# A change to a kernel

A Trainium2 kernel in raw Bass. Each change is traced through the code before it is run; then its result is given, and at the end why.

## The inputs

The reference program's inputs, by name, type and shape:

~~~text
x: float32 [8, 256, 256]
ctx_1024: float32 [8, 256, 256]
mask_BxS2_if1: int32 [8, 256]
mask_Bx1xS2_ik0: int32 [8, 1, 256]
g_xattn: float32 [4]
g_ffn: float32 [4]
L0_xattn_Wq: float32 [256, 256]
L0_xattn_Wk: float32 [256, 256]
L0_xattn_Wv: float32 [256, 256]
L0_xattn_Wcq: float32 [256, 256]
L0_xattn_Wck: float32 [256, 256]
L0_xattn_Wcv: float32 [256, 256]
L0_xattn_gamma: float32 [256]
L0_xattn_beta: float32 [256]
L0_xattn_W1: float32 [256, 256]
L0_xattn_b1: float32 [256]
L0_ffn_router_W: float32 [256, 15]
L0_ffn_router_b: float32 [15]
L0_ffn_sW1: float32 [256, 256]
L0_ffn_sb1: float32 [256]
L0_ffn_sW2: float32 [256, 256]
L0_ffn_sb2: float32 [256]
L0_ffn_eW1: float32 [15, 256, 256]
L0_ffn_eb1: float32 [15, 256]
L0_ffn_eW2: float32 [15, 256, 256]
L0_ffn_eb2: float32 [15, 256]
L1_xattn_Wq: float32 [256, 256]
L1_xattn_bq: float32 [256]
L1_xattn_Wk: float32 [256, 256]
L1_xattn_bk: float32 [256]
L1_xattn_Wv: float32 [256, 256]
L1_xattn_bv: float32 [256]
L1_xattn_Wo: float32 [256, 256]
L1_xattn_bo: float32 [256]
L1_ffn_gate_w: float32 [8, 256]
L1_ffn_expert_gate: float32 [8, 704, 256]
L1_ffn_expert_up: float32 [8, 704, 256]
L1_ffn_expert_down: float32 [8, 256, 704]
L1_ffn_shared_gate: float32 [704, 256]
L1_ffn_shared_up: float32 [704, 256]
L1_ffn_shared_down: float32 [256, 704]
L2_xattn_Wq: float32 [256, 256]
L2_xattn_bq: float32 [256]
L2_xattn_Wk: float32 [256, 256]
L2_xattn_bk: float32 [256]
L2_xattn_Wv: float32 [256, 256]
L2_xattn_bv: float32 [256]
L2_xattn_Wo: float32 [256, 256]
L2_xattn_bo: float32 [256]
L2_ffn_ln_gamma: float32 [256]
L2_ffn_ln_beta: float32 [256]
L2_ffn_Wr: float32 [8, 256]
L2_ffn_W12: float32 [8, 2048, 256]
L2_ffn_W3: float32 [8, 256, 1024]
L3_xattn_ln_gamma: float32 [256]
L3_xattn_ln_beta: float32 [256]
L3_xattn_w_q: float32 [256, 1024]
L3_xattn_w_kv: float32 [256, 2048]
L3_xattn_w_out: float32 [1024, 256]
L3_xattn_b_out: float32 [256]
L3_xattn_gate: float32 [1]
L3_ffn_shared_up: float32 [1, 256, 1024]
L3_ffn_shared_down: float32 [1, 1024, 256]
L3_ffn_routed_up: float32 [8, 256, 1024]
L3_ffn_routed_down: float32 [8, 1024, 256]
L3_ffn_router_w: float32 [256, 8]
~~~

## The kernel

This version passes the check below. Parts that the changes do not touch are left out, as marked.

~~~python
from contextlib import ExitStack
import numpy as np
import concourse.bass as bass
from concourse import mybir
from concourse.alu_op_type import AluOpType as ALU
F32 = mybir.dt.float32
F32R = mybir.dt.float32r
BF16 = mybir.dt.bfloat16
I32 = mybir.dt.int32
ACT = mybir.ActivationFunctionType
AX = mybir.AxisListType
P = 128
B = 8
S = 256
D = 256
N = B * S
T = N // P
KC = D // P
TB = S // P
# ... lines 20 to 22 left out
BIG = 3.0e38
# ... lines 24 to 32 left out
    for lo, end in zip(edges, edges[1:]):
# ... lines 34 to 43 left out
    for _ in range(3):
# ... lines 45 to 59 left out
        v.tensor_scalar(dst[:, t, :], src[:, t, :], st["mv"][:, t, 0:1], st["rstd"][:, t:t + 1],
                        ALU.subtract, ALU.mult)
    v.drain()
def mm3(pe, out, lhs, rhs, first, last, **kw):
    pe.matmul(out, lhs[0], rhs[0], start=first, stop=False, **kw)
    pe.matmul(out, lhs[0], rhs[1], start=False, stop=False, **kw)
    return pe.matmul(out, lhs[1], rhs[0], start=False, stop=last, **kw)
class Alloc:
    def __init__(self, nc, ctx, name):
        self.nc, self.ctx, self.name, self.sems = nc, ctx, name, []
        ctx.callback(self.close)
    def close(self):
        if self.sems:
            self.nc.clear_and_free_semaphores(self.sems)
            self.nc.all_engine_barrier()
    def sb(self, name, shape, dt=F32):
        return self.ctx.enter_context(self.nc.sbuf_tensor(f"{self.name}_{name}", shape, dt))
    def ps(self, name, shape, dt=F32):
        return self.ctx.enter_context(self.nc.psum_tensor(f"{self.name}_{name}", shape, dt))
    def sem(self, name):
        self.sems.append(self.nc.alloc_semaphore(f"{self.name}_{name}"))
        return self.sems[-1]
def moe_phase(nc, G, name, layer, E, K, FC, glu, func, shared, w_dram, rw_dram, rb_dram=None,
              biases=False, renorm=False, eps_sum=0.0, cap=None, clip=None, inner_norm=None, add_input=False,
              jobs=()):
# ... lines 85 to 97 left out
    NS = max(FC, 8) if JT == 4 else FC
# ... lines 99 to 105 left out
    x, ident = G["x"], G["ident"]
    tg = G["tanh_g"][:, 4 + layer:5 + layer]
    with ExitStack() as ctx:
        A = Alloc(nc, ctx, name)
        sb, ps, sem = A.sb, A.ps, A.sem
# ... lines 111 to 117 left out
            nT = R.sb("nT", [P, 2, KC, 512])
            bn, mv = R.sb("bn", [P, T, 6]), R.sb("mv", [P, T, 2])
            rstd, nb, tmp = (R.sb(n, [P, T]) for n in ("rstd", "nb", "tmp"))
# ... lines 121 to 127 left out
            cnt, cnti = R.sb("cnt", [P, E]), R.sb("cnti", [P, E], I32)
# ... lines 129 to 144 left out
            shifted, exped, mask_ready, rank_ready, rows_out = (R.sem(s) for s in ("shifted", "exped", "mask_ready", "rank_ready", "rows_out"))
# ... lines 146 to 194 left out
                    def _(pool):
                        pool.wait_ge(loaded, 16 * n_loads)
                        for q in range(QT):
                            pool.wait_ge(scaled, q + 1)
                            blk4 = n_all[:, 4 * q:4 * q + 4, :]
                            pool.tensor_tensor(blk4, blk4, gb[:, 1, :].rearrange("p (o d) -> p o d", o=1).broadcast_to([P, 4, D]),
                                               ALU.add).then_inc(n_ready, 1)
# ... lines 202 to 376 left out
            xT = [[M.sb(f"xT{h}{q}", [P, KC, BS], F32R) for q in range(2)] for h in ("hi", "lo")]
            act_sb = [M.sb(f"act{q}", [P, BS]) for q in range(RG)]
            h_f = [M.sb(f"h_f{q}", [P, BS]) for q in range(RG)] if glu else act_sb
            hh = [[M.sb(f"h{h}{q}", [P, BS], F32R) for q in range(RG)] for h in ("hi", "lo")]
# ... lines 381 to 704 left out
    cs = np.stack([np.cos(f), -np.sin(f), np.sin(f)], 1).astype(np.float32).reshape(TB, P, 3, 8).transpose(1, 0, 2, 3)
# ... lines 706 to 717 left out
        A = Alloc(nc, ctx, "set")
        loaded = A.sem("loaded")
        before = A.sb("before", [P, P])
# ... lines 721 to 723 left out
            def _(sp):
                sp.dma_start(G["x"][:, :, :], I["x"].rearrange("b (t p) d -> p (b t) d", p=P)).then_inc(loaded, 16)
                for q, name in enumerate(("g_xattn", "g_ffn")):
                    sp.dma_start(g8[:, 4 * q:4 * q + 4], I[name].rearrange("(a n) -> a n", a=1).broadcast_to([P, 4])).then_inc(loaded, 16)
                for name in ("ident", "below_e", "iota_e", "iota_b"):
                    sp.dma_start(G[name].ap(), I[name]).then_inc(loaded, 16)
                sp.dma_start(before[:, :], I["before"]).then_inc(loaded, 16)
                sp.wait_ge(loaded, 16 * 8)
            @block.vector
            def _(v):
                v.memset(G["ones_bf"][:, :], 1.0)
                v.wait_ge(loaded, 16 * 8)
                v.tensor_copy(G["before_bf"][:, :], before[:, :])
            @block.scalar
            def _(act):
                act.wait_ge(loaded, 16 * 8)
                act.activation(G["tanh_g"][:, :], g8[:, :], ACT.Tanh)
                act.activation(G["identr"][:, :], G["ident"][:, :], ACT.Copy)
def globals_of(nc, A):
    G = {
        "x": A.sb("x", [P, T, D]),
        "ident": A.sb("ident", [P, P]),
        "identr": A.sb("identr", [P, P], F32R),
        "before_bf": A.sb("before_bf", [P, P], BF16),
        "ones_bf": A.sb("ones_bf", [P, P], BF16),
# ... lines 749 to 751 left out
        "bn": A.sb("bn", [P, T, 6]),
        "tanh_g": A.sb("tanh_g", [P, 8]),
        "rows_x": nc.dram_tensor("rows_x", [XROWS, D], F32).ap(),
        "ctxT": [nc.dram_tensor(f"ctxT_{h}", [B, P, KC, S], F32).ap() for h in ("hi", "lo")],
        "rows_y": nc.dram_tensor("rows_y", [XROWS, D], F32).ap(),
    }
    return G
def final_phase(nc, G, out):
    with ExitStack() as ctx:
        A = Alloc(nc, ctx, "fin")
        stored = A.sem("stored")
        with nc.Block() as block:
            @block.sync
            def _(sp):
                sp.dma_start(out.rearrange("b (t p) d -> p (b t) d", p=P), G["x"][:, :, :]).then_inc(stored, 16)
                sp.wait_ge(stored, 16)
def moe_layer(nc, G, I, layer, jobs=()):
# ... lines 769 to 781 left out
def pack_chunks(ups, down, b1=None, b2=None):
    e, _, f = ups[0].shape
# ... lines 784 to 789 left out
    if b1 is not None:
        parts.append(b1.reshape(e, fc, P, 1))
        parts.append(np.broadcast_to(b2.reshape(e, fc, 1, P), (e, fc, P, P)))
    return np.ascontiguousarray(np.concatenate(parts, 3))
def lay_out(inp):
    a = {k: np.asarray(v) for k, v in inp.items()}
# ... lines 796 to 814 stand in the diff
    out["moe_w0"] = pack_chunks([cat(a["L0_ffn_sW1"], a["L0_ffn_eW1"])], cat(a["L0_ffn_sW2"], a["L0_ffn_eW2"]),
                                cat(a["L0_ffn_sb1"], a["L0_ffn_eb1"]), cat(a["L0_ffn_sb2"], a["L0_ffn_eb2"]))
    out["moe_w1"] = pack_chunks([tr(cat(a["L1_ffn_shared_gate"], a["L1_ffn_expert_gate"])), tr(cat(a["L1_ffn_shared_up"], a["L1_ffn_expert_up"]))],
                                tr(cat(a["L1_ffn_shared_down"], a["L1_ffn_expert_down"])))
    out["rw1"] = np.ascontiguousarray(tr(a["L1_ffn_gate_w"]))
    w12 = tr(a["L2_ffn_W12"])
# ... lines 821 to 824 left out
def stats_all(v, src, bn, st, nmean, rstd):
# ... lines 826 to 832 left out
    v.tensor_scalar(nmean, st["mv"][:, :, 0], -1.0, None, ALU.mult)
    rsqrt(v, rstd, st["mv"][:, :, 1], st["tmp"][:, :], 1e-5)
def load_split(nc, name, jobs, st_cols, loads=None, vector_first=None, scalar_first=None, pool_work=None):
    with ExitStack() as ctx:
        A = Alloc(nc, ctx, name)
        NR = 4
        raw = [A.sb(f"raw{q}", [P, st_cols]) for q in range(NR)]
        came = [A.sem(f"came{q}") for q in range(NR)]
        hi_done, lo_done = A.sem("hi_done"), A.sem("lo_done")
        with nc.Block() as block:
            @block.sync
            def _(sp):
                if loads:
                    loads(sp)
                for n, (src, hi, lo) in enumerate(jobs):
                    if n >= NR:
                        sp.wait_ge(lo_done, n - NR + 1)
                    sp.dma_start(raw[n % NR][:, 0:src.shape[1]], src).then_inc(came[n % NR], 16)
            @block.scalar
            def _(act):
                if scalar_first:
                    scalar_first(act)
                for n, (src, hi, lo) in enumerate(jobs):
                    act.wait_ge(came[n % NR], 16 * (n // NR + 1))
                    act.activation(hi, raw[n % NR][:, 0:src.shape[1]], ACT.Copy).then_inc(hi_done, 1)
            @block.vector
            def _(v):
                if vector_first:
                    vector_first(v)
                for n, (src, hi, lo) in enumerate(jobs):
                    v.wait_ge(hi_done, n + 1)
                    v.tensor_tensor(lo, raw[n % NR][:, 0:src.shape[1]], hi.bitcast(F32), ALU.subtract).then_inc(lo_done, 1)
            if pool_work:
                @block.gpsimd
# ... lines 867 to 873 stand in the diff
    for n in ("q", "k", "v"):
        for k in range(KC):
            for c in range(0, HD, 512):
                e = min(c + 512, HD)
                jobs.append((weights[n][k * P:(k + 1) * P, c:e], w[n][0][:, k, c:e], w[n][1][:, k, c:e]))
# ... lines 879 to 881 left out
def heads_phase(nc, G, I, name, layer, dh, weights, w, mask=None, rotary=False, inner=None, biases=None, gate=None):
    H = 16
    small = dh == 16
    GH = 4 if small else 2
    NGR = H // GH
    OC = NGR
    LEAD = 3
    scale = 1.0 / float(np.sqrt(dh))
    HD = H * dh
    if small:
        ROUNDS = [(3, "nT", 0), (4, "q", 0), (5, "k", 0), (8, "v", 0), (9, "qT", 0), (10, "kT", 0), (11, "qT", 1), (12, "kT", 1),
                  (13, "qT", 2), (14, "kT", 2), (15, "qT", 3), (15, "kT", 3)]
        OWN = []
    else:
        ROUNDS = [(4, "nT", 0), (5, "nT", 1), (6, "qT", 0), (7, "kT", 0), (8, "qT", 1), (9, "kT", 1), (10, "V0", 0), (10, "qT", 2),
# ... lines 897 to 902 left out
    with ExitStack() as ctx:
        A = Alloc(nc, ctx, name)
        sb, ps, sem = A.sb, A.ps, A.sem
        hl = lambda n, shape: [sb(f"{n}_{h}", shape, F32R) for h in ("hi", "lo")]
        x, ident, identr = G["x"], G["ident"], G["identr"]
        wq, wk, wv, wo = (w[n] for n in ("q", "k", "v", "o"))
        nmean, rstd = ([sb(f"{n}{q}", [P, T]) for q in range(2 if inner else 1)] for n in ("nmean", "rstd"))
        tg = sb("tg", [P, 1])
        bo = sb("bo", [P, D])
# ... lines 912 to 914 left out
            b3 = sb("b3", [P, 3, D])
            MT = TB if rotary else 1
            mask16 = sb("mask16", [P, B, MT, S], BF16)
            ident16 = sb("ident16", [P, P], BF16)
            kq = sb("kq", [P, B * TB])
            cs = sb("cs", [P, TB, 3, 8]) if rotary else None
            vp = sb("vp", [P, TB, 4, 640], F32R)
        else:
            QT = hl("QT", [P, H, S])
        with ExitStack() as c2:
            R = Alloc(nc, c2, name + "p")
            st = {"mv": R.sb("mv", [P, T, 2]), "tmp": R.sb("tmp", [P, T])}
            loaded, tg_ready, once, normed = (R.sem(n) for n in ("loaded", "tg_ready", "once", "normed"))
# ... lines 928 to 930 left out
                mi = R.sb("mi", [P, B, S], I32)
                row0 = R.sb("row0", [P, B, S], BF16)
                causal, causal16 = (R.sb("causal", [P, TB, S]), R.sb("causal16", [P, TB, S], BF16)) if rotary else (None, None)
            n_loads = 1 + (2 if inner else 0) + (gate is not None) + ((4 + 2 * rotary) if small else 0)
            def loads(sp):
                def row(dst, src, n):
                    sp.dma_start(dst, src.rearrange("(a d) -> a d", a=1).broadcast_to([P, n])).then_inc(loaded, 16)
# ... lines 938 to 960 left out
                    v.tensor_tensor(tg[:, :], gate_sb[:, :], G["tanh_g"][:, layer:layer + 1], ALU.mult)
                else:
                    v.tensor_copy(tg[:, :], G["tanh_g"][:, layer:layer + 1])
# ... lines 964 to 996 left out
        n_sb = sb("n", [P, TB, D])
        nT = hl("nT", [P, KC, S])
        cT = hl("cT", [P, KC, S])
        if small:
            QT, KT = sb("QT", [P, 8, S], F32R), sb("KT", [P, 8, S], F32R)
            qf, kf, vf = sb("qf", [P, TB, D]), sb("kf", [P, TB, D]), sb("vf", [P, TB, D])
            qs, ks = (sb(n, [P, TB * H, 4, dh], F32R) for n in ("qs", "ks"))
            if rotary:
                r1, r2 = sb("turn1", [P, TB, D]), sb("turn2", [P, TB, D])
        else:
            KT = hl("KT", [P, 8, S])
            V = hl("V", [P, TB, HD])
        p_sb = [sb(f"p{q}", [P, TB, S]) for q in range(4)]
        nm, rs, ri = (sb(n, [P, 4, TB]) for n in ("nm", "rs", "ri"))
        pT = [[sb(f"pT{h}{q}", [P, KC, S], F32R) for q in range(4)] for h in ("hi", "lo")]
        OT = hl("OT", [P, OC, S])
        s_ps = [ps(f"s{q}", [P, TB, S]) for q in range(2)]
        t_ps = [ps(f"t{q}", [P, KC, S]) for q in range(2)]
        o_ps = [ps(f"o{q}", [P, 512]) for q in range(2)]
        r_ps = [ps(f"r{q}", [P, 512]) for q in range(2)]
        c_in, normed = sem("c_in"), sem("normed")
        s_ready, m_ready, e_done, r_done, n_done, t_ready, ph_done, pl_done, pv_done, oh_done, ol_done, out_ready, x_done = (
            sem(n) for n in ("s_ready", "m_ready", "e_done", "r_done", "n_done", "t_ready", "ph_done", "pl_done", "pv_done",
                             "oh_done", "ol_done", "out_ready", "x_done"))
        n_ready, rd_ready, rd_hi, rd_done, f_raw, f_ready, v_ready, v_half = (
            sem(n) for n in ("n_ready", "rd_ready", "rd_hi", "rd_done", "f_raw", "f_ready", "v_ready", "v_half"))
# ... lines 1023 to 1026 left out
        def rounds_at(h, last):
            return [(pos, kind, part) for pos, (slot, kind, part) in enumerate(body_rounds(last)) if slot == h]
# ... lines 1029 to 1031 left out
        def done_by(kind, part=0):
            return [(r[1], r[2]) for r in BODY].index((kind, part)) + 1
        def _(v):
                if small:
                    v.memset(vp[:, :, :, :].bitcast(F32), 0.0)
                else:
                    v.memset(QT[0][:, :, :].bitcast(F32), 0.0)
                    v.memset(QT[1][:, :, :].bitcast(F32), 0.0)
# ... lines 1040 to 1047 left out
        def bc_t(a, n):
            return a.rearrange("p (o n) -> p o n", o=1).broadcast_to([P, TB, n])
        with nc.Block() as block:
# ... lines 1051 to 1124 left out
                def project(i, lo, nxt):
                    wait(pe, ol_done, i, lo, NGR, (nxt + 1) * NGR)
                    out = o_ps[1][:, :].rearrange("p (t d) -> p t d", t=TB)
                    for t in range(TB):
                        for c in range(OC):
                            mm = mm3(pe, out[:, t, :], [a[:, c, t * P:(t + 1) * P] for a in OT], [a[:, c, :] for a in wo], c == 0, c == OC - 1)
                    mm.then_inc(out_ready, 1)
# ... lines 1132 to 1403 left out
            def _(pool):
                def normalize(i, lo, s):
                    wait(pool, r_done, i, lo, H, s + 1)
                    pool.tensor_tensor(p_sb[s % 4][:, :, :], p_sb[s % 4][:, :, :],
                                       ri[:, s % 4, :].rearrange("p (t o) -> p t o", o=1).broadcast_to([P, TB, S]), ALU.mult).then_inc(n_done, 1)
# ... lines 1409 to 1412 left out
                def norm(i, lo, turn):
# ... lines 1414 to 1427 left out
                    pool.drain().then_inc(n_ready, 1)
                def rotate_products(i, lo, turn, kind):
                    j = ("q", "k").index(kind)
                    f = (qf, kf)[j]
                    wait(pool, f_raw, i, lo, 2, 2 * turn + j + 1)
                    half = lambda y, e: y[:, :, :].rearrange("p t (h e d) -> p t h e d", e=2, d=8)[:, :, :, e, :]
                    tab = lambda q, n: cs[:, :, q, :].rearrange("p t (o d) -> p t o d", o=1).broadcast_to([P, TB, n, 8])
# ... lines 1435 to 1439 left out
                def rotate_sum(i, lo, turn, kind):
# ... lines 1441 to 1445 left out
                    ins.then_inc(f_ready, 1)
                def add_bias(i, lo, turn):
                    wait(pool, x_done, i, lo, 1, turn + 1)
                    pool.tensor_tensor(x_of(i, turn), x_of(i, turn), bc_t(bo[:, :], D), ALU.add)
# ... lines 1450 to 1455 left out
                def body(i, lo, hi):
                    for h in range(H):
# ... lines 1458 to 1460 left out
                            norm(i, lo, 1)
                        if rotary and h in (4, 6) and hi < B - 1:
                            rotate_products(i, lo, 1, "q" if h == 4 else "k")
                        if rotary and h in (5, 7) and hi < B - 1:
                            rotate_sum(i, lo, 1, "q" if h == 5 else "k")
                        if h == 9 and lo > 0:
# ... lines 1467 to 1472 stand in the diff
    if layer == 2:
        return {"q": I["L2_xattn_Wq"], "k": I["L2_xattn_Wk"], "v": I["L2_xattn_Wv"], "o": I["L2_Wo"], "bo": I["L2_xattn_bo"]}
    return {"q": I["L3_xattn_w_q"], "k": I["L3_w_k"], "v": I["L3_w_v"], "o": I["L3_xattn_w_out"], "bo": I["L3_xattn_b_out"]}
def attention_layer(nc, G, I, layer, w=None):
    if layer == 0:
# ... lines 1478 to 1488 stand in the diff
def single_phase(nc, G, I, name, weights, rows):
    NU, NT = 2, 4
    C = NT * P
    scale = -1.0 / 16.0
    W = {"Wq": 0, "Wk": 1, "Wv": 2, "Wcq": 3, "Wck": 4, "Wcv": 5, "W1": 6}
    PRODUCTS = ["nT", "QT", "KT", "cT", "V", "S", "cKT", "pT", "A", "cV", "hT", "cQT", "cS", "cpT", "cA", "h2T", "F"]
    NP = len(PRODUCTS)
    at = PRODUCTS.index
# ... lines 1497 to 1501 left out
    with ExitStack() as ctx:
        A = Alloc(nc, ctx, name)
        sb, sem = A.sb, A.sem
        hl = lambda n, shape: [sb(f"{n}_{h}", shape, F32R) for h in ("hi", "lo")]
        x, ident, tg = G["x"], G["ident"], G["tanh_g"][:, 0:1]
# ... lines 1507 to 1512 left out
        U = range(NU)
        per = lambda n, shape: [sb(f"{n}{u}", shape) for u in U]
        hl_u = lambda n: [hl(f"{n}{u}", [P, 2, 512]) for u in U]
        n_sb, p_sb, a_sb, h_sb, s_m = (per(n, [P, NT, D]) for n in ("n", "p", "a", "h", "s_m"))
        xT, QT, KT, V, pT, cT = (hl_u(n) for n in ("xT", "QT", "KT", "V", "pT", "cT"))
        c_raw, h2_sb = per("c_raw", [P, NT, D]), per("h2", [P, NT, D])
        st_n = [{n: sb(f"n_{n}{u}", shape) for n, shape in (("bn", [P, 4, 6]), ("mv", [P, 4, 2]), ("rstd", [P, 4]), ("tmp", [P, 4]), ("nb", [P, 4]))} for u in U]
        nm, rs, ri = (per(n, [P, NT]) for n in ("nm", "rs", "ri"))
        st = [{"bn": sb(f"bn{u}", [P, 4, 6]), "mv": sb(f"mv{u}", [P, 4, 2]), "rstd": sb(f"rstd{u}", [P, 4]), "tmp": sb(f"tmp{u}", [P, 4])} for u in U]
        gamma, beta, b1 = (sb(n, [P, D]) for n in ("gamma", "beta", "b1"))
        causal = sb("causal", [P, TB, S])
        ps = [[A.ps(f"ps{u}{q}", [P, 2, 512]) for q in range(2)] for u in U]
        per_sem = lambda n: [sem(f"{n}{u}") for u in U]
        var_ready, rstd_ready, product, hi_done, used, n_stats, n_ready, rows_ready, m_ready, e_ready, c_in, c_out, gated, unit_done = (
            per_sem(n) for n in ("var_ready", "rstd_ready", "product", "hi_done", "used", "n_stats", "n_ready", "rows_ready", "m_ready", "e_ready", "c_in", "c_out", "gated", "unit_done"))
        loaded, zeroed = sem("loaded"), sem("zeroed")
# ... lines 1529 to 1538 left out
            def _(sp):
                for dst, src in zip((gamma, beta, b1), rows):
                    sp.dma_start(dst[:, :], src.rearrange("(a d) -> a d", a=1).broadcast_to([P, D])).then_inc(loaded, 16)
                sp.dma_start(causal[:, :, :], I["causal"]).then_inc(loaded, 16)
                sp.wait_ge(loaded, 64)
            @block.gpsimd
            def _(pool):
                pool.memset(zeros[:, :, :], 0.0)
                pool.memset(minus_half[:, :], -0.5)
# ... lines 1548 to 1672 left out
                    v.tensor_scalar(s["tmp"][:, :], s["mv"][:, :, 1], eps, None, ALU.add).then_inc(var_ready[u], 1)
# ... lines 1674 to 1752 left out
def build_program(nc, I, out):
    with ExitStack() as ctx:
        G = globals_of(nc, Alloc(nc, ctx, "g"))
# ... lines 1756 to 1775 left out
~~~

## The check

Each version is built for the chip and then run in the instruction-level simulator with its race detector on. The run must end, and the outputs must be finite and agree with the reference within bounds. A version can fail by a data race, a semaphore race, a deadlock, NaN or inf, wrong values, a read of memory that it has not written, or a refusal by the build. The simulator fills memory that was never written with NaN and refuses most reads of bytes that still belong to an earlier tile.

## Change 1, to the kernel above

~~~diff
--- before.py
+++ after.py
@@ -796,19 +796,19 @@
     tr = lambda w: np.swapaxes(w, -1, -2)
     cat = lambda s, e: np.concatenate([s[None], e], 0)
     out = dict(constants())
-    for k in ("ctx_1024", "mask_BxS2_if1", "L1_xattn_bo", "L2_xattn_bq", "L2_xattn_bk", "L2_xattn_bv", "L2_xattn_bo", "L2_xattn_Wq",
+    for k in ("ctx_1024", "L1_xattn_bo", "L2_xattn_bq", "L2_xattn_bk", "L2_xattn_bv", "L2_xattn_bo", "L2_xattn_Wq",
               "L2_xattn_Wk", "L2_xattn_Wv", "L3_xattn_ln_gamma", "L3_xattn_ln_beta", "L3_xattn_w_q", "L3_xattn_w_out", "L3_xattn_b_out",
               "L3_xattn_gate", "L0_xattn_Wq", "L0_xattn_Wk", "L0_xattn_Wv", "L0_xattn_Wcq", "L0_xattn_Wck", "L0_xattn_Wcv",
               "L0_xattn_gamma", "L0_xattn_beta", "L0_xattn_W1", "L0_xattn_b1"):
         out[k] = a[k]
     turn = lambda w: np.ascontiguousarray(w.reshape(*w.shape[:-1], 16, 8, 2).swapaxes(-1, -2).reshape(w.shape))
-    twice = lambda w: np.ascontiguousarray(np.broadcast_to(w.reshape(16, 1, 16, D), (16, 2, 16, D)).reshape(512, D))
     for n in ("q", "k"):
         out[f"L1_W{n}"] = turn(np.ascontiguousarray(tr(a[f"L1_xattn_W{n}"])))
         out[f"L1_b{n}"] = turn(a[f"L1_xattn_b{n}"])
     out["L1_Wv"], out["L1_bv"] = np.ascontiguousarray(tr(a["L1_xattn_Wv"])), a["L1_xattn_bv"]
-    out["L1_Wo"], out["L2_Wo"] = twice(tr(a["L1_xattn_Wo"])), twice(a["L2_xattn_Wo"])
-    out["mask2"] = a["mask_Bx1xS2_ik0"].reshape(B, S)
+    out["L1_Wo"], out["L2_Wo"] = np.ascontiguousarray(tr(a["L1_xattn_Wo"])), a["L2_xattn_Wo"]
+    by_token = lambda m: np.ascontiguousarray(m.reshape(B * TB, P).T)
+    out["mask1"], out["mask2"] = by_token(a["mask_BxS2_if1"]), by_token(a["mask_Bx1xS2_ik0"])
     out["L3_w_k"], out["L3_w_v"] = (np.ascontiguousarray(a["L3_xattn_w_kv"][:, 1024 * q:1024 * (q + 1)]) for q in range(2))
     for k in ("x", "g_xattn", "g_ffn", "L0_ffn_router_W", "L0_ffn_router_b", "L2_ffn_ln_gamma", "L2_ffn_ln_beta", "L3_ffn_router_w"):
         out[k] = a[k]
@@ -867,7 +867,7 @@
                 def _(pool):
                     pool_work(pool)
 def head_weights(A, dh, weights):
-    HD, OC = 16 * dh, 4 if dh == 16 else 8
+    HD, OC = 16 * dh, 2 if dh == 16 else 8
     w = {n: [A.sb(f"w{n}_{h}", [P, KC, HD], F32R) for h in ("hi", "lo")] for n in ("q", "k", "v")}
     w["o"] = [A.sb(f"wo_{h}", [P, OC, D], F32R) for h in ("hi", "lo")]
     jobs = []
@@ -1467,6 +1467,473 @@
                             add_bias(i, lo, -1)
                 run_loop(pool, B, CUTS, body)
                 add_bias(B - 1, B - 1, 0)
+def small_phase(nc, G, I, name, layer, weights, w, mask, biases, rotary):
+    H, dh, L = 16, 16, 8
+    NS = B * H
+    scale = 0.25
+    NEG = -1.0e9 if rotary else -BIG
+    QB = 384 if rotary else 512
+    MC = 3 if rotary else 2
+    plan = [(-4, "nT", 0), (-3, "q", 0), (-2, "k", 0), (1, "v", 0), (3, "qT", 0), (5, "kT", 0), (6, "qT", 1), (7, "kT", 1),
+            (8, "qT", 2), (10, "kT", 2), (11, "qT", 3), (15, "kT", 3), (13, "mt", 0), (17, "mt", 1), (21, "mt", 2), (25, "mt", 3),
+            (26, "OT", 0), (34, "OT", 1), (36, "out", 0)]
+    ROUNDS = sorted(((16 * (b - 1) + at, kind, b, part) for b in range(B) for at, kind, part in plan), key=lambda r: r[0])
+    POS = {r[1:]: i for i, r in enumerate(ROUNDS)}
+    ON_ACT = ("qT", "mt")
+    USED = {}
+    for r in ROUNDS:
+        USED[r[1:]] = 1 + sum((k in ON_ACT) == (r[1] in ON_ACT) for k, _, _ in USED)
+    FIRST, LAST = ROUNDS[0][0], ROUNDS[-1][0] + 1
+    def rounds_at(s):
+        return [r[1:] for r in ROUNDS if r[0] == s]
+    def batch_at(s, at):
+        b = (s - at) // 16 + 1
+        return b if (s - at) % 16 == 0 and 0 <= b < B else None
+    with ExitStack() as ctx:
+        A = Alloc(nc, ctx, name)
+        sb, ps, sem = A.sb, A.ps, A.sem
+        hl = lambda n, shape: [sb(f"{n}_{h}", shape, F32R) for h in ("hi", "lo")]
+        x, ident, identr = G["x"], G["ident"], G["identr"]
+        wq, wk, wv, wo = (w[n] for n in ("q", "k", "v", "o"))
+        nmean, rstd = sb("nmean", [P, T]), sb("rstd", [P, T])
+        st = {"mv": sb("mv", [P, T, 2]), "tmp": sb("tmp", [P, T])}
+        tg, bo, b3 = sb("tg", [P, 1]), sb("bo", [P, D]), sb("b3", [P, 3, D])
+        mi = sb("mi", [P, B * TB], I32)
+        km = sb("km", [P, B * TB])
+        if rotary:
+            cs = sb("cs", [P, TB, 3, 8])
+            tri_f, tri, ident16 = sb("tri_f", [P, P]), sb("tri", [P, 2, P], BF16), sb("ident16", [P, P], BF16)
+            bad, ok16, kq = sb("bad", [P, B, TB]), sb("ok16", [P, B, TB], BF16), sb("kq", [P, B, TB])
+            dg, dgc = sb("dg", [P, B, TB, P], BF16), sb("dgc", [P, B, P], BF16)
+            ind = sb("ind", [P, B, P])
+            r1, r2 = sb("turn1", [P, TB, D]), sb("turn2", [P, TB, D])
+        n_sb = sb("n", [P, TB, D])
+        nT, cT = hl("nT", [P, KC, S]), hl("cT", [P, KC, S])
+        qf, kf = sb("qf", [P, TB, D]), sb("kf", [P, TB, D])
+        qs, ks = (sb(n, [P, TB, H, 4, dh], F32R) for n in ("qs", "ks"))
+        QT = [sb(f"QT{q}", [P, 2, H // 2, S], F32R) for q in range(2)]
+        KT = [sb(f"KT{q}", [P, H // 2, S], F32R) for q in range(2)]
+        vp = [sb(f"vp{q}", [P, KC, H, dh + 1]) for q in range(2)]
+        p_sb = [sb(f"p{q}", [P, QB]) for q in range(3)]
+        mm_sb = [sb(f"mm{q}", [P, 2, 2, TB]) for q in range(2)]
+        m3 = sb("m3", [P, 2, 2, MC])
+        mT = [sb(f"mT{q}", [8, P], F32R) for q in range(2)]
+        ri = sb("ri", [P, 16])
+        o_sb = sb("o", [P, TB, D])
+        OT = hl("OT", [P, 2, S])
+        s_ps = [ps(f"s{q}", [P, 512]) for q in range(2)]
+        t_ps = [ps(f"t{q}", [P, 512]) for q in range(2)]
+        o_ps = [ps(f"o{q}", [P, 512]) for q in range(2)]
+        r_ps = [ps(f"r{q}", [P, 512]) for q in range(2)]
+        loaded, c_in, row_in = sem("loaded"), sem("c_in"), sem("row_in")
+        stats, masked, counted, kq_done, dg_done, ind_ready, ind_done = (
+            sem(n) for n in ("stats", "masked", "counted", "kq_done", "dg_done", "ind_ready", "ind_done"))
+        n_ready, aux_done, f_raw, f_ready, laid_hi, laid_lo = (sem(n) for n in ("n_ready", "aux_done", "f_raw", "f_ready", "laid_hi", "laid_lo"))
+        tri_ready, cleared, rd_ready, rd_act, rd_dve, nT_hi, OT_hi = (sem(n) for n in ("tri_ready", "cleared", "rd_ready", "rd_act", "rd_dve", "nT_hi", "OT_hi"))
+        s_ready, m_done, mq_ready, mt_done, st_ready, e_done, pv_done, on_done, x_done = (
+            sem(n) for n in ("s_ready", "m_done", "mq_ready", "mt_done", "st_ready", "e_done", "pv_done", "on_done", "x_done"))
+        n_loads = 5 + 2 * rotary
+        def bc_t(a):
+            return a.rearrange("p (o n) -> p o n", o=1).broadcast_to([P, TB, D])
+        def both(bank):
+            return bank[:, :].rearrange("p (c s) -> p c s", c=2)
+        def done(kind, b, part=0):
+            return USED[(kind, b, part)]
+        with nc.Block() as block:
+            @block.sync
+            def _(sp):
+                def load_c(b):
+                    if b > 0:
+                        sp.wait_ge(rd_ready, POS[("v", b - 1, 0)] + 1)
+                    for h in range(2):
+                        sp.dma_start(cT[h][:, :, :].bitcast(F32), G["ctxT"][h][b]).then_inc(c_in, 16)
+                def row(dst, src):
+                    sp.dma_start(dst, src.rearrange("(a d) -> a d", a=1).broadcast_to([P, D])).then_inc(loaded, 16)
+                sp.dma_start(mi[:, :], mask).then_inc(loaded, 16)
+                for q in range(3):
+                    row(b3[:, q, :], biases[q])
+                row(bo[:, :], weights["bo"])
+                if rotary:
+                    sp.dma_start(cs[:, :, :, :], I["rotary"]).then_inc(loaded, 16)
+                    sp.dma_start(tri_f[:, :], I["causal"][:, 0, 0:P]).then_inc(loaded, 16)
+                load_c(0)
+                for s in range(FIRST, LAST):
+                    for kind, b, part in rounds_at(s):
+                        if kind == "mt":
+                            n = 4 * b + part
+                            sp.wait_ge(mt_done, n + 1)
+                            for e in range(2):
+                                sp.dma_start(QT[b % 2][64 * e + 49:64 * e + 50, e, 2 * part:2 * part + 2, :].bitcast(F32),
+                                             mT[n % 2][4 * e:4 * e + 4, :].bitcast(F32)).then_inc(row_in, 16)
+                        if kind == "v" and b < B - 1:
+                            load_c(b + 1)
+            @block.tensor
+            def _(pe):
+                def scores(s):
+                    b, h = divmod(s, H)
+                    j = h // 4
+                    if h % 4 == 0:
+                        pe.wait_ge(rd_act, done("qT", b, j))
+                        pe.wait_ge(rd_dve, done("kT", b, j))
+                    if s == H:
+                        pe.wait_ge(cleared, 2)
+                    if s >= 2:
+                        pe.wait_ge(m_done, s - 1)
+                    bank, q, k = s_ps[s % 2], QT[b % 2], KT[b % 2]
+                    if rotary:
+                        pe.matmul(bank[:, P:3 * P], ident16[:, :], tri[:, :, :], start=True, stop=False, skip_group_check=True)
+                        pe.matmul(bank[:, 0:2 * P], q[:, h % 2, h // 2, 0:P], k[:, h // 2, :], start=False, stop=False, skip_group_check=True)
+                        mm = pe.matmul(bank[:, 2 * P:3 * P], q[:, h % 2, h // 2, P:S], k[:, h // 2, 0:P], start=False, stop=True, skip_group_check=True)
+                    else:
+                        for t in range(TB):
+                            mm = pe.matmul(bank[:, t * S:(t + 1) * S], q[:, h % 2, h // 2, t * P:(t + 1) * P], k[:, h // 2, :], start=(t == 0), stop=True,
+                                           skip_group_check=True)
+                    mm.then_inc(s_ready, 1)
+                def shifted(s):
+                    b, h = divmod(s, H)
+                    if h % 4 == 0:
+                        pe.wait_ge(row_in, 32 * (4 * b + h // 4 + 1))
+                    if s >= 2:
+                        pe.wait_ge(e_done, s - 1)
+                    bank, q, k = t_ps[s % 2], QT[b % 2], KT[b % 2]
+                    if rotary:
+                        if s == 0:
+                            pe.wait_ge(dg_done, 1)
+                        pe.matmul(bank[:, P:3 * P], tri[:, 0, :], dg[:, b, :, :], start=True, stop=False, skip_group_check=True)
+                        pe.matmul(bank[:, 0:S], k[:, h // 2, 0:P], q[:, h % 2, h // 2, :], start=False, stop=False, skip_group_check=True)
+                        mm = pe.matmul(bank[:, S:S + P], k[:, h // 2, P:S], q[:, h % 2, h // 2, 0:P], start=False, stop=True, skip_group_check=True)
+                    else:
+                        for c in range(KC):
+                            mm = pe.matmul(bank[:, c * S:(c + 1) * S], k[:, h // 2, c * P:(c + 1) * P], q[:, h % 2, h // 2, :], start=(c == 0), stop=True,
+                                           skip_group_check=True)
+                    mm.then_inc(st_ready, 1)
+                def values(s):
+                    b, h = divmod(s, H)
+                    g, half = h % 8, s // 8
+                    if h == 0:
+                        pe.wait_ge(rd_dve, done("v", b))
+                    if g == 0 and half >= 2:
+                        pe.wait_ge(on_done, half - 1)
+                    out = o_ps[half % 2][:, 0:16 * (dh + 1)].rearrange("p (t h c) -> p t h c", t=2, h=8)
+                    v = vp[b % 2]
+                    if rotary and g == 0:
+                        if s == 0:
+                            pe.wait_ge(ind_done, 2)
+                        pe.matmul(out[:, 1, :, :], ind[:, b, :], v[:, 1, 8 * (h // 8):8 * (h // 8) + 8, :], start=True, stop=False, skip_group_check=True)
+                    pe.wait_ge(e_done, s + 1)
+                    p = p_sb[s % 3]
+                    if rotary:
+                        blocks = [(0, 0, 0), (1, 0, P), (0, 1, 2 * P)]
+                    else:
+                        blocks = [(t, c, c * S + t * P) for c in range(KC) for t in range(TB)]
+                    for i, (t, c, at) in enumerate(blocks):
+                        mm = pe.matmul(out[:, t, g, :], p[:, at:at + P], v[:, c, h, :], start=(not rotary and g == 0 and i == 0),
+                                       stop=(i == len(blocks) - 1), skip_group_check=True)
+                    mm.then_inc(pv_done, 1)
+                def project(bank, src, w_, swap=False):
+                    for t in range(TB):
+                        at = (1 - t if swap else t) * P
+                        for k in range(KC):
+                            mm = mm3(pe, bank[:, t * D:(t + 1) * D], [y[:, k, at:at + P] for y in src], [y[:, k, :] for y in w_],
+                                     k == 0, k == KC - 1)
+                    return mm
+                def round_(kind, b, part):
+                    pos = POS[(kind, b, part)]
+                    bank = r_ps[pos % 2]
+                    if pos >= 2:
+                        before = ROUNDS[pos - 2][1:]
+                        pe.wait_ge(rd_act if before[0] in ON_ACT else rd_dve, USED[before])
+                    if kind == "nT":
+                        pe.wait_ge(n_ready, b + 1)
+                        for k in range(KC):
+                            for t in range(TB):
+                                mm = pe.transpose(bank[:, k * S + t * P:k * S + (t + 1) * P], n_sb[:, t, k * P:(k + 1) * P], ident[:, :])
+                    elif kind == "q":
+                        pe.wait_ge(rd_dve, done("nT", b))
+                        mm = project(bank, nT, wq)
+                    elif kind == "k":
+                        pe.wait_ge(c_in, 32 * (b + 1))
+                        mm = project(bank, cT, wk)
+                    elif kind == "v":
+                        mm = project(bank, cT, wv)
+                    elif kind in ("qT", "kT"):
+                        if part == 0:
+                            pe.wait_ge(aux_done, b + 1)
+                            pe.wait_ge(laid_lo, 2 * b + 1 + (kind == "kT"))
+                        flat = (qs if kind == "qT" else ks)[:, :, :, :, :].rearrange("p t h g d -> p t (h g d)")
+                        for c in range(2):
+                            for t in range(TB):
+                                at = c * S + (1 - t if kind == "qT" else t) * P
+                                mm = pe.transpose(bank[:, at:at + P].bitcast(F32R), flat[:, t, (2 * part + c) * P:(2 * part + c + 1) * P], identr[:, :])
+                    elif kind == "mt":
+                        n = 4 * b + part
+                        pe.wait_ge(mq_ready, n + 1)
+                        mm = pe.transpose(bank[0:8, 0:P], mm_sb[n % 2][:, :, :, :].rearrange("p e a t -> p (e a t)"), ident[:, :])
+                    elif kind == "OT":
+                        pe.wait_ge(on_done, 2 * b + part + 1)
+                        for t in range(TB):
+                            mm = pe.transpose(bank[:, t * P:(t + 1) * P], o_sb[:, t, part * P:(part + 1) * P], ident[:, :])
+                    else:
+                        pe.wait_ge(rd_dve, done("OT", b, 1))
+                        mm = project(bank, OT, wo, swap=True)
+                    mm.then_inc(rd_ready, 1)
+                if rotary:
+                    pe.wait_ge(masked, 1)
+                    cnt = r_ps[0][:, 0:B * TB].rearrange("p (b t) -> p b t", t=TB)
+                    pe.matmul(cnt, G["before_bf"][:, :], ok16[:, :, :], start=True, stop=False, skip_group_check=True)
+                    pe.matmul(cnt[:, :, 1], G["ones_bf"][:, :], ok16[:, :, 0], start=False, stop=True, skip_group_check=True).then_inc(counted, 1)
+                    pe.wait_ge(kq_done, 1)
+                    pe.wait_ge(tri_ready, 1)
+                pe.wait_ge(cleared, 1)
+                for s in range(FIRST, max(LAST, NS + 2)):
+                    if rotary and s == -7:
+                        pe.wait_ge(dg_done, 1)
+                        for q in range(2):
+                            pe.matmul(o_ps[q][:, :], G["ones_bf"][:, :], dgc[:, 4 * q:4 * q + 4, :], start=True, stop=True).then_inc(ind_ready, 1)
+                    if 0 <= s + L < NS:
+                        scores(s + L)
+                    if 0 <= s < NS:
+                        shifted(s)
+                    for r in rounds_at(s):
+                        round_(*r)
+                    if 0 <= s - 1 < NS:
+                        values(s - 1)
+            @block.scalar
+            def _(act):
+                def weights_of(s):
+                    act.wait_ge(st_ready, s + 1)
+                    if s >= 3:
+                        act.wait_ge(pv_done, s - 2)
+                    act.activation(p_sb[s % 3][:, :], t_ps[s % 2][:, 0:QB], ACT.Exp).then_inc(e_done, 1)
+                def lay_hi(b, kind):
+                    f, dst = (qf, qs) if kind == "q" else (kf, ks)
+                    act.wait_ge(f_ready, 2 * b + 1 + (kind == "k"))
+                    if b > 0:
+                        act.wait_ge(rd_ready, POS[(kind + "T", b - 1, 3)] + 1)
+                    src = f[:, :, :].rearrange("p t (h d) -> p (t h) d", d=dh)
+                    flat = dst[:, :, :, :, :].rearrange("p t h g d -> p (t h) g d")
+                    src = src.rearrange("p n (o d) -> p n o d", o=1).broadcast_to([P, TB * H, 2, dh])
+                    act.activation(flat[:, :, 0:2, :] if kind == "q" else flat[:, :, 0:3:2, :], src, ACT.Copy).then_inc(laid_hi, 1)
+                def round_(kind, b, part):
+                    pos = POS[(kind, b, part)]
+                    bank = r_ps[pos % 2]
+                    if kind == "nT":
+                        act.wait_ge(rd_ready, pos + 1)
+                        act.activation(nT[0][:, :, :], both(bank), ACT.Copy).then_inc(nT_hi, 1)
+                    elif kind == "qT":
+                        act.wait_ge(rd_ready, pos + 1)
+                        if b >= 2:
+                            act.wait_ge(st_ready, 16 * (b - 2) + 4 * part + 4)
+                        for e in range(2):
+                            ins = act.activation(QT[b % 2][64 * e:64 * e + 64, e, 2 * part:2 * part + 2, :], both(bank)[64 * e:64 * e + 64], ACT.Copy)
+                        ins.then_inc(rd_act, 1)
+                    elif kind == "mt":
+                        n = 4 * b + part
+                        act.wait_ge(rd_ready, pos + 1)
+                        if n >= 2:
+                            act.wait_ge(row_in, 32 * (n - 1))
+                        act.activation(mT[n % 2][:, :], bank[0:8, 0:P], ACT.Copy, scale=-1.0)
+                        act.drain().then_inc(mt_done, 1)
+                        act.drain().then_inc(rd_act, 1)
+                    elif kind == "OT":
+                        act.wait_ge(rd_ready, pos + 1)
+                        act.activation(OT[0][:, part, :], bank[:, 0:S], ACT.Copy).then_inc(OT_hi, 1)
+                if rotary:
+                    act.wait_ge(loaded, 16 * n_loads)
+                    act.activation(tri[:, :, :], tri_f[:, :].rearrange("p (o k) -> p o k", o=1).broadcast_to([P, 2, P]), ACT.Copy, scale=-1.0)
+                    act.activation(ident16[:, :], ident[:, :], ACT.Copy)
+                    act.drain().then_inc(tri_ready, 1)
+                for s in range(FIRST, max(LAST, NS + 2)):
+                    if 0 <= s < NS:
+                        weights_of(s)
+                    if rotary and s == -6:
+                        for q in range(2):
+                            act.wait_ge(ind_ready, q + 1)
+                            act.activation(ind[:, 4 * q:4 * q + 4, :], o_ps[q][:, :].rearrange("p (b k) -> p b k", k=P), ACT.Copy).then_inc(ind_done, 1)
+                    for at, kind in ((0, "q"), (2, "k")):
+                        if batch_at(s, at) is not None:
+                            lay_hi(batch_at(s, at), kind)
+                    for r in rounds_at(s):
+                        round_(*r)
+            @block.vector
+            def _(v):
+                def largest(s):
+                    b, h = divmod(s, H)
+                    n, e, a = s // 4, h % 2, h % 4 // 2
+                    v.wait_ge(s_ready, s + 1)
+                    if h % 4 == (3 if rotary else 0) and n >= 2:
+                        v.wait_ge(rd_ready, POS[("mt", (n - 2) // 4, (n - 2) % 4)] + 1)
+                    m = m3 if rotary else mm_sb[n % 2]
+                    v.tensor_reduce(m[:, e, a, :], s_ps[s % 2][:, 0:QB].rearrange("p (c k) -> p c k", c=MC), AX.X, ALU.max).then_inc(m_done, 1)
+                    if h % 4 == 3:
+                        if rotary:
+                            v.drain()
+                            v.tensor_tensor(mm_sb[n % 2][:, :, :, 0], m3[:, :, :, 0], m3[:, :, :, 1], ALU.max)
+                            v.tensor_copy(mm_sb[n % 2][:, :, :, 1], m3[:, :, :, 2])
+                        v.drain().then_inc(mq_ready, 1)
+                def lay_lo(b, kind):
+                    f, dst = (qf, qs) if kind == "q" else (kf, ks)
+                    v.wait_ge(laid_hi, 2 * b + 1 + (kind == "k"))
+                    src = f[:, :, :].rearrange("p t (h d) -> p (t h) d", d=dh)
+                    flat = dst[:, :, :, :, :].rearrange("p t h g d -> p (t h) g d")
+                    lo, hi = (2, 0) if kind == "q" else (1, 0)
+                    v.tensor_tensor(flat[:, :, lo, :], src, flat[:, :, hi, :].bitcast(F32), ALU.subtract).then_inc(laid_lo, 1)
+                def normalize(half):
+                    b, g = divmod(half, 2)
+                    v.wait_ge(pv_done, 8 * half + 8)
+                    if half >= 2:
+                        v.wait_ge(rd_ready, POS[("OT", b - 1, g)] + 1)
+                    o = o_ps[half % 2][:, 0:16 * (dh + 1)].rearrange("p (n c) -> p n c", c=dh + 1)
+                    v.reciprocal(ri[:, :], o[:, :, dh])
+                    v.drain()
+                    out = o_sb[:, :, g * P:(g + 1) * P].rearrange("p t (h d) -> p t h d", d=dh)
+                    o4 = o_ps[half % 2][:, 0:16 * (dh + 1)].rearrange("p (t h c) -> p t h c", t=2, h=8)
+                    r4 = ri[:, :].rearrange("p (t h o) -> p t h o", t=2, o=1).broadcast_to([P, 2, 8, dh])
+                    v.tensor_tensor(out, o4[:, :, :, 0:dh], r4, ALU.mult).then_inc(on_done, 1)
+                def round_(kind, b, part):
+                    pos = POS[(kind, b, part)]
+                    bank = r_ps[pos % 2]
+                    if kind == "nT":
+                        v.wait_ge(nT_hi, b + 1)
+                        v.tensor_tensor(nT[1][:, :, :], both(bank), nT[0][:, :, :].bitcast(F32), ALU.subtract).then_inc(rd_dve, 1)
+                    elif kind in ("q", "k"):
+                        v.wait_ge(rd_ready, pos + 1)
+                        f, j = (qf, 0) if kind == "q" else (kf, 1)
+                        if b > 0:
+                            v.wait_ge(laid_hi, 2 * b - 1 + j)
+                        v.scalar_tensor_tensor(f[:, :, :], both(bank), scale if kind == "q" else 1.0, bc_t(b3[:, j, :]), ALU.mult, ALU.add)
+                        v.drain().then_inc(rd_dve, 1)
+                        v.drain().then_inc(f_raw if rotary else f_ready, 1)
+                    elif kind == "v":
+                        v.wait_ge(rd_ready, pos + 1)
+                        if b >= 2:
+                            v.wait_ge(pv_done, 16 * (b - 1))
+                        heads = lambda a: a.rearrange("p t (h d) -> p t h d", d=dh)
+                        v.tensor_tensor(vp[b % 2][:, :, :, 0:dh], heads(both(bank)), heads(bc_t(b3[:, 2, :])), ALU.add).then_inc(rd_dve, 1)
+                    elif kind == "kT":
+                        v.wait_ge(rd_ready, pos + 1)
+                        if b >= 2:
+                            v.wait_ge(st_ready, 16 * (b - 2) + 4 * part + 4)
+                        v.tensor_copy(KT[b % 2][:, 2 * part:2 * part + 2, :], both(bank)).then_inc(rd_dve, 1)
+                    elif kind == "OT":
+                        v.wait_ge(OT_hi, 2 * b + part + 1)
+                        v.tensor_tensor(OT[1][:, part, :], bank[:, 0:S], OT[0][:, part, :].bitcast(F32), ALU.subtract).then_inc(rd_dve, 1)
+                    elif kind == "out":
+                        v.wait_ge(rd_ready, pos + 1)
+                        xb = x[:, TB * b:TB * b + TB, :]
+                        v.scalar_tensor_tensor(xb, both(bank), tg[:, 0:1], xb, ALU.mult, ALU.add)
+                        v.drain().then_inc(rd_dve, 1)
+                        v.drain().then_inc(x_done, 1)
+                stats_all(v, None, G["bn"], st, nmean[:, :], rstd[:, :])
+                v.drain().then_inc(stats, 1)
+                v.wait_ge(loaded, 16 * n_loads)
+                v.tensor_copy(tg[:, :], G["tanh_g"][:, layer:layer + 1])
+                v.tensor_scalar(km[:, :], mi[:, :], 0.0, NEG, ALU.is_equal, ALU.mult)
+                v.tensor_scalar(b3[:, 0, :], b3[:, 0, :], scale, None, ALU.mult)
+                if rotary:
+                    flat = lambda y: y[:, :, :].rearrange("p b t -> p (b t)")
+                    v.tensor_scalar(flat(bad), mi[:, :], 0.0, None, ALU.is_equal)
+                    v.drain()
+                    v.tensor_scalar(flat(ok16), flat(bad), -1.0, 1.0, ALU.mult, ALU.add)
+                    v.drain().then_inc(masked, 1)
+                    v.wait_ge(counted, 1)
+                    v.tensor_tensor(flat(kq), r_ps[0][:, 0:B * TB], flat(bad), ALU.subtract)
+                    v.drain()
+                    v.tensor_scalar(flat(kq), flat(kq), 1.0, 0.0, ALU.add, ALU.max)
+                    v.drain()
+                    v.tensor_scalar(flat(kq), flat(kq), 1.0, None, ALU.min)
+                    v.drain()
+                v.drain().then_inc(kq_done, 1)
+                v.tensor_scalar(bo[:, :], bo[:, :], tg[:, :], None, ALU.mult)
+                for s in range(FIRST, max(LAST, NS + 2)):
+                    if 0 <= s + L < NS:
+                        largest(s + L)
+                    if rotary and s == -8:
+                        for b in range(B):
+                            for t in range(TB):
+                                v.tensor_scalar(dg[:, b, t, :], ident[:, :], kq[:, b, t:t + 1], None, ALU.mult)
+                        v.drain()
+                        for b in range(B):
+                            v.tensor_tensor(dgc[:, b, :], ident[:, :], dg[:, b, 0, :], ALU.subtract)
+                        v.drain().then_inc(dg_done, 1)
+                    for at, kind in ((0, "q"), (2, "k")):
+                        if batch_at(s, at) is not None:
+                            lay_lo(batch_at(s, at), kind)
+                    for r in rounds_at(s):
+                        round_(*r)
+                    if s >= 9 and (s - 9) % 8 == 0 and (s - 9) // 8 < 2 * B:
+                        normalize((s - 9) // 8)
+            @block.gpsimd
+            def _(pool):
+                def norm(b):
+                    if b > 0:
+                        pool.wait_ge(rd_ready, POS[("nT", b - 1, 0)] + 1)
+                    for t in range(TB):
+                        at = TB * b + t
+                        ins = pool.tensor_scalar(n_sb[:, t, :], x[:, at, :], nmean[:, at:at + 1], rstd[:, at:at + 1], ALU.add, ALU.mult)
+                    ins.then_inc(n_ready, 1)
+                def aux(b):
+                    if b > 0:
+                        pool.wait_ge(rd_ready, POS[("kT", b - 1, 3)] + 1)
+                    for t in range(TB):
+                        cols = lambda y: y[:, TB * b + t:TB * b + t + 1].broadcast_to([P, H])
+                        if rotary:
+                            pool.tensor_copy(qs[:, t, :, 3, 0], kq[:, b, t:t + 1].broadcast_to([P, H]))
+                        pool.tensor_copy(ks[:, t, :, 3, 0], cols(km))
+                    pool.drain().then_inc(aux_done, 1)
+                def rotate(b, kind):
+                    j = ("q", "k").index(kind)
+                    f = (qf, kf)[j]
+                    pool.wait_ge(f_raw, 2 * b + j + 1)
+                    half = lambda y, e: y[:, :, :].rearrange("p t (h e d) -> p t h e d", e=2, d=8)[:, :, :, e, :]
+                    tab = lambda q, n: cs[:, :, q, :].rearrange("p t (o d) -> p t o d", o=1).broadcast_to([P, TB, n, 8])
+                    pool.tensor_tensor(r1[:, :, :].rearrange("p t (h d) -> p t h d", d=8), f[:, :, :].rearrange("p t (h d) -> p t h d", d=8),
+                                       tab(0, 32), ALU.mult)
+                    pool.tensor_tensor(half(r2, 0), half(f, 1), tab(1, 16), ALU.mult)
+                    pool.tensor_tensor(half(r2, 1), half(f, 0), tab(2, 16), ALU.mult)
+                    pool.drain()
+                    ins = pool.tensor_tensor(f[:, :, :], r1[:, :, :], r2[:, :, :], ALU.add)
+                    if kind == "q":
+                        pool.drain()
+                        for t in range(TB):
+                            ins = pool.tensor_scalar(f[:, t, :], f[:, t, :], kq[:, b, t:t + 1], None, ALU.mult)
+                    ins.then_inc(f_ready, 1)
+                def add_bias(b):
+                    pool.wait_ge(x_done, b + 1)
+                    xb = x[:, TB * b:TB * b + TB, :]
+                    pool.tensor_tensor(xb, xb, bc_t(bo[:, :]), ALU.add)
+                def clear(q):
+                    for e in range(2):
+                        pool.drain()
+                        pool.memset(QT[q][64 - 64 * e:128 - 64 * e, e, :, :].bitcast(F32), 0.0)
+                for y in (qs, ks):
+                    pool.memset(y[:, :, :, 3, :].bitcast(F32), 0.0)
+                pool.drain()
+                if not rotary:
+                    pool.memset(qs[:, :, :, 3, 0].bitcast(F32), 1.0)
+                pool.memset(ks[:, :, :, 3, 1].bitcast(F32), 1.0)
+                for q in range(2):
+                    pool.memset(vp[q][:, :, :, dh].rearrange("p c h -> p (c h)"), 1.0)
+                pool.drain()
+                pool.wait_ge(stats, 1)
+                norm(0)
+                clear(0)
+                pool.drain().then_inc(cleared, 1)
+                pool.wait_ge(kq_done, 1)
+                for b in range(B):
+                    if b > 0:
+                        norm(b)
+                    aux(b)
+                    if rotary:
+                        rotate(b, "q")
+                        rotate(b, "k")
+                    if b == 0:
+                        clear(1)
+                        pool.drain().then_inc(cleared, 1)
+                    if b >= 2:
+                        add_bias(b - 2)
+                for b in (B - 2, B - 1):
+                    add_bias(b)
 def head_sources(I, layer):
     if layer == 1:
         return {"q": I["L1_Wq"], "k": I["L1_Wk"], "v": I["L1_Wv"], "o": I["L1_Wo"], "bo": I["L1_xattn_bo"]}
@@ -1478,11 +1945,9 @@
         single_phase(nc, G, I, "att0", {n: I["L0_xattn_" + n] for n in ("Wq", "Wk", "Wv", "Wcq", "Wck", "Wcv", "W1")},
                      (I["L0_xattn_gamma"], I["L0_xattn_beta"], I["L0_xattn_b1"]))
     if layer == 1:
-        heads_phase(nc, G, I, "att1", 1, 16, head_sources(I, 1), w, mask=I["mask_BxS2_if1"], rotary=True,
-                    biases=(I["L1_bq"], I["L1_bk"], I["L1_bv"]))
+        small_phase(nc, G, I, "att1", 1, head_sources(I, 1), w, I["mask1"], (I["L1_bq"], I["L1_bk"], I["L1_bv"]), True)
     if layer == 2:
-        heads_phase(nc, G, I, "att2", 2, 16, head_sources(I, 2), w, mask=I["mask2"],
-                    biases=(I["L2_xattn_bq"], I["L2_xattn_bk"], I["L2_xattn_bv"]))
+        small_phase(nc, G, I, "att2", 2, head_sources(I, 2), w, I["mask2"], (I["L2_xattn_bq"], I["L2_xattn_bk"], I["L2_xattn_bv"]), False)
     if layer == 3:
         heads_phase(nc, G, I, "att3", 3, 64, head_sources(I, 3), w,
                     inner=(I["L3_xattn_ln_gamma"], I["L3_xattn_ln_beta"]), gate=I["L3_xattn_gate"])
~~~

### Trace

1. Hunks in order.
 - `lay_out`: `twice` goes; `L1_Wo`, `L2_Wo` become 256 rows; `mask1`, `mask2` become [128, 16] via `by_token`.
 - `head_weights`: `OC` 4 to 2 for dh 16, so `wo` is [P, 2, D].
 - New `small_phase`: eight PSUM tiles of [P, 512], about 32 semaphores, QT/KT/vp doubled, p_sb tripled, and the DMA'd row 49 of QT.
 - `attention_layer`: layers 1 and 2 call it.

2. Weights and masks. `reshape(B * TB, P).T` gives column b*TB+t, as `km[:, TB*b+t]` reads. The new OT has two 128-row chunks, matching 256 rows of Wo. The jobs that load `wo` are left out. `stats_all(v, None, G["bn"], ...)` depends on left-out lines too; the signature takes a separate `bn`.

3. Space. PSUM is 4 pairs of 2 KiB, exactly 8 banks. In SBUF, QT is 32768 bytes, KT 16384, qs/ks 16384, vp 4352; the rest adds some 45 KiB. With x at 16 KiB and weights at 16 KiB this is far below the limit.

4. Layout. Each head takes 64 columns: q is hi, hi, lo, aux; k is hi, lo, hi, aux. Two heads fill a 128-column chunk, so the transposed head of parity e sits at partitions 64e. `QT[b % 2][64*e:64*e+64, e, ...]` takes it, and `clear` zeroes the other half: partitions 64-127 for e=0, 0-63 for e=1. Row 48 is kq (or 1) against km; row 49 is 0 at first against 1. The zero row is right for `scores`, which finds the maximum without a shift.

5. Does the row DMA match? `mm_sb` flattens to rows 4e+2a+t, so `mT[4e:4e+4]` is (a, t, p), and the destination is two heads by 256 columns. Both have 512 elements in that order. Query tiles are stored swapped (`1 - t`) and `project(..., swap=True)` undoes it. Whether the builder accepts [1, 2, 256] against [4, 128] is not printed; the Trainium skill states no equal-shape rule.

6. Could DMAs n and n+1 both count towards one `row_in` wait? The Trainium skill's page on DMA warns that two in flight on one semaphore may satisfy a wait early. The mt round n is at slot 4n-3 (13, 17, 21, 25 minus 16). `shifted(4n)` waits `32*(n+1)` at slot 4n, and PE issues mt round n+1 only at 4n+1. DMA n+1 hangs on that round through ACT and `mt_done`, so only the two halves of n are in flight. First trip n=0: wait 32 at s=0. Last, n=31: wait 1024 at s=124. Closed by PE's program order. `c_in` is likewise protected by the wait on the v round.

7. Row 49 against its readers. `mq_ready` n follows `largest(4n+3)`, so all four scores have been read before the DMA writes. ACT rewrites QT for b>=2 after `st_ready` 16(b-2)+4part+4, and PE had waited for `row_in` before those matmuls.

8. Round accounting. rd_act counts qT and mt; rd_dve counts the others; each consumer walks `ROUNDS` in order. nT and OT are read first by ACT, then by DVE after `nT_hi` or `OT_hi`, and only DVE releases the bank. No two engines share a bank at once. The rotary count in r_ps[0] is read before `kq_done`, which PE awaits before round 0.

9. Deadlock, middle batch b=4. q round at slot 45, k at 46, kT(3,3) at 47, lay_hi q at 48. Pool `aux(4)` waits for kT(3,3), then rotates after f_raw; `add_bias(1)` waited for out(1), slot 36. ACT at 48 waits for rotate, which needs only slots up to 47. `scores(64)` runs at 56, after qT(4,0) at 51 and kT(4,0) at 53. j=3 is at 68, after kT at 63. For b=0, FIRST is -20 and scores(0) is at -8, after -13 and -11. `clear(1)` depends only on batch 0's q and k rounds; scores(16) at s=8 waits `cleared` 2. The last out is slot 132, and LAST is 133; the final normalize is at 129. No cycle.

10. Accumulation bits. Rotary scores: `tri` starts the bank over P:3P; the Trainium skill's PSUM page says the start clears the whole bank's bits, so 0:P is overwritten and P:3P is added to. `shifted` repeats this. In `values`, `ind` starts and writes t=1 for eight heads; t=0 is overwritten by c=0 and added to by c=1. Non-rotary starts once at g=0, i=0. The next half in that bank waits `on_done`. This holds.

11. Mathematics of fully masked queries. kq = clamp(before - bad + 1) is 1 when an allowed key exists at or before the query. With kq=0, q and row 48 become 0, so its keys score 0 and weigh 1. Tile-0 queries lack key tile 1 in `blocks`; `ind` = 1 - kq adds those values and ones. For tile 1 both key tiles are present. Non-rotary fully masked rows cancel -3e38 with its own maximum. The sign `scale=-1.0` on `causal` requires a positive constant, whose lines are left out; `single_phase` also uses a negative scale.

12. Buffer reuse. p_sb[s%3]: ACT waits pv_done s-2. t_ps: PE waits e_done s-1. s_ps: m_done s-1. mm_sb: mt(n-2) at the first write to it, h%4 of 0 or 3. qs/ks: lay_hi and aux wait for the previous part-3 transpose; aux's kT wait also covers qT. qf/kf: DVE waits laid_hi of b-1. vp: pv_done 16(b-1). OT(b+1, 0) at slot 16b+26 follows out(b) at 16b+20.

13. Same-engine reads after writes. DVE drains between bad, ok16, kq, dg and dgc; tg and b3 are drained before `kq_done`. Pool drains between r1/r2, the sum and the kq product, and between the memsets of the aux group. `ri` is drained before use. Vp's ones are drained before `cleared`, which PE awaits.

14. Operand legality. Pool touches no PSUM; GpSimd's inputs are SBUF. Free sizes stay at or below 512. Partition starts for engines are 0 or 64; only the DMA uses 49 and 113. `mT` starts at 0 for ACT.

15. Weighing. No fault is found on the printed lines. The riskiest new access is the DMA into row 49 of QT, closed by `pe.wait_ge(row_in, 32 * (4 * b + h // 4 + 1))` with the next mt round after it. Residual risk lies in the builder's shape check of that DMA and in unseen constants. The forecast is a pass.

Verdict before the run: it passes the check (chance of passing: 70 in 100).

### Result

The version passed the check. It also gave the right result on a Trainium2 chip.

## Why change 1 passed

A near version failed with a semaphore race:

~~~text
SemaphoreRace: Pool (I-19860) increments semaphore 116:att2_cleared from 2 to 3 and is not ordered after PE (I-15813)'s wait for it >= 2, which can be met by Activation (I-18335) (incremented it to 1) and also by this update: on hardware the wait may pass after either.
~~~

From that version to this one:

~~~diff
--- before.py
+++ after.py
@@ -1530,5 +1530,5 @@
             sem(n) for n in ("stats", "masked", "counted", "kq_done", "dg_done", "ind_ready", "ind_done"))
         n_ready, aux_done, f_raw, f_ready, laid_hi, laid_lo = (sem(n) for n in ("n_ready", "aux_done", "f_raw", "f_ready", "laid_hi", "laid_lo"))
-        cleared, rd_ready, rd_act, rd_dve, nT_hi, OT_hi = (sem(n) for n in ("cleared", "rd_ready", "rd_act", "rd_dve", "nT_hi", "OT_hi"))
+        tri_ready, cleared, rd_ready, rd_act, rd_dve, nT_hi, OT_hi = (sem(n) for n in ("tri_ready", "cleared", "rd_ready", "rd_act", "rd_dve", "nT_hi", "OT_hi"))
         s_ready, m_done, mq_ready, mt_done, st_ready, e_done, pv_done, on_done, x_done = (
             sem(n) for n in ("s_ready", "m_done", "mq_ready", "mt_done", "st_ready", "e_done", "pv_done", "on_done", "x_done"))
@@ -1576,4 +1576,6 @@
                         pe.wait_ge(rd_act, done("qT", b, j))
                         pe.wait_ge(rd_dve, done("kT", b, j))
+                    if s == H:
+                        pe.wait_ge(cleared, 2)
                     if s >= 2:
                         pe.wait_ge(m_done, s - 1)
@@ -1682,5 +1684,6 @@
                     pe.matmul(cnt[:, :, 1], G["ones_bf"][:, :], ok16[:, :, 0], start=False, stop=True, skip_group_check=True).then_inc(counted, 1)
                     pe.wait_ge(kq_done, 1)
-                pe.wait_ge(cleared, 2)
+                    pe.wait_ge(tri_ready, 1)
+                pe.wait_ge(cleared, 1)
                 for s in range(FIRST, max(LAST, NS + 2)):
                     if rotary and s == -7:
@@ -1740,7 +1743,5 @@
                     act.activation(tri[:, :, :], tri_f[:, :].rearrange("p (o k) -> p o k", o=1).broadcast_to([P, 2, P]), ACT.Copy, scale=-1.0)
                     act.activation(ident16[:, :], ident[:, :], ACT.Copy)
-                    act.drain().then_inc(cleared, 1)
-                else:
-                    act.drain().then_inc(cleared, 1)
+                    act.drain().then_inc(tri_ready, 1)
                 for s in range(FIRST, max(LAST, NS + 2)):
                     if 0 <= s < NS:
~~~

The place that broke in the near version was the count on `cleared`. `small_phase` raises it on Pool only, by `pool.drain().then_inc(cleared, 1)` after `clear(0)` and again after `clear(1)`. With one engine incrementing in program order, `pe.wait_ge(cleared, 1)` means `clear(0)` is done, and `pe.wait_ge(cleared, 2)` at `s == H` means both are.

In the near version Activation also incremented `cleared`, and PE waited once for 2, meaning Activation plus `clear(0)`. The message shows Activation making 1 and Pool taking it from 2 to 3, so Pool's two increments could meet that wait without Activation.

It names att2. There `rotary` is false, so Pool skips `rotate` and its `f_raw` wait, and `clear(1)` depends on no PE round. In att1 that wait places it behind PE's rounds.

The repair gives Activation its own `tri_ready`, drops the empty att2 drain, and counts Pool alone. The rule, that a wait must not be one that an uncounted increment can meet while ordered neither after the wait nor after the increments it counted, fits the message.

The added wait at `s == H` is probably a second guard: PE's `qT` round of batch 1 already waits `aux_done` 2, which Pool raises after `clear(1)`. Removing it is not run. The chip run was right for the passing version; no chip run of the near one is shown.

The trace in hindsight. The forecast was right. No step decided it by the count's ownership: steps 9 and 13 touch `cleared`, but none says that Pool alone increments it.

Step 9 is false in "clear(1) depends only on batch 0's q and k rounds": that holds for att1 through `f_raw`. In att2 Pool needs only `stats` and `kq_done` before `clear(1)`, and no PE round, which is what made the near version race.

Its slots recount: 45, 46, 47, 56, 68, 132 and 129 are correct, as are the 32 semaphores of step 1 and the 1024 of step 6. Step 14's "Free sizes stay at or below 512" holds for the matmuls only: `lay_hi` copies 1024 elements per partition and each memset in `clear` covers 2048, and the build accepted both.

Step 5 left the builder's shape acceptance open, and step 11 the sign of `causal`; step 2 rested on left-out lines. The passing run settles all three for this build and its inputs.

To carry over. When a new phase lets several engines increment one semaphore, check for each wait whether a later increment of one engine could replace the missing one of another, separately for each mode flag that removes waits.
